# A change to a kernel

A Trainium2 kernel in raw Bass. Each change is traced through the code before it is run; then its result is given, and at the end why.

## The inputs

From the reference program:

~~~python
kernel_name = 'mk_decoder_postln_d1_seqx_r4_c9a954'
~~~

The reference program's inputs, by name, type and shape:

~~~text
x: float32 [32, 128, 512]
ctx_2048: float32 [32, 128, 512]
L0_attn_in_proj_w: float32 [2192, 512]
L0_attn_conv_w: float32 [1152, 4]
L0_attn_conv_b: float32 [1152]
L0_attn_dt_bias: float32 [16]
L0_attn_A_log: float32 [16]
L0_attn_D: float32 [16]
L0_attn_norm_w: float32 [1024]
L0_attn_out_proj_w: float32 [512, 1024]
L0_xattn_Wq: float32 [512, 512]
L0_xattn_bq: float32 [512]
L0_xattn_Wk: float32 [512, 512]
L0_xattn_bk: float32 [512]
L0_xattn_Wv: float32 [512, 512]
L0_xattn_bv: float32 [512]
L0_xattn_Wo: float32 [512, 512]
L0_xattn_bo: float32 [512]
L0_ffn_w_gate: float32 [2048, 512]
L0_ffn_w_up: float32 [2048, 512]
L0_ffn_w_down: float32 [512, 2048]
~~~

## The kernel

This version passes the check below. Parts that the changes do not touch are left out, as marked.

~~~python
from contextlib import ExitStack
import concourse.bass as bass
from concourse import mybir
ALU = mybir.AluOpType
ACT = mybir.ActivationFunctionType
F32 = mybir.dt.float32
F32R = mybir.dt.float32r
BF16 = mybir.dt.bfloat16
AX_X = mybir.AxisListType.X
P = 128
SEQ = 128
GROUP = 4
D = 512
KD = D // P
COLS = GROUP * SEQ
# ... lines 16 to 18 left out
TAPS = 4
HA, DA = 16, 32
FF = 2048
KF = FF // P
MAGIC = 12582912.0
LN_EPS, RMS_EPS, Q_EPS = 1e-5, 1e-6, 1e-5
class Chain:
    def __init__(self, eng, sem, per_group):
        self.eng, self.sem, self.per_group, self.g, self.n = eng, sem, per_group, 0, 0
# ... lines 28 to 50 left out
def mamba_phase(nc, x, x_t, w_in_t, conv_w, conv_b, dt_bias, a_log, d_skip, norm_w, w_out_t, x1):
# ... lines 52 to 64 left out
    FOR_NEXT = ("x", "dtp", "bc", "dt", "bct")
    ctx = ExitStack()
    with ctx:
        def sb(name, shape, dt=F32):
            return ctx.enter_context(nc.sbuf_tensor(name, shape, dt))
        def ps(name, shape):
            return ctx.enter_context(nc.psum_tensor(name, shape, F32))
        def sem(name):
            return ctx.enter_context(nc.semaphore(name))
# ... lines 74 to 83 left out
        ones, scrap, minus_half = (columns[:, i:i + 1] for i in range(3))
# ... lines 85 to 101 left out
        work = [ps(f"work{b}", [P, COLS]) for b in range(4)]
# ... lines 103 to 121 left out
        z_done, bc_taps_done, h_taps_done, gate_done, g_m_done, hdt_done, ss_done, resid_done = (
# ... lines 123 to 262 left out
        def _(act):
# ... lines 264 to 292 left out
            def bc(g, _):
# ... lines 294 to 296 left out
                for i in range(2):
                    act.activation(bc_t[:, i], bank_of[("bc", 0)][i * NS:(i + 1) * NS, :], ACT.Identity, bias=cb_bc[:, i:i + 1],
                                   scale=cw_bc[:, i, TAPS - 1:TAPS]).then_inc(bc_tap, 1)
# ... lines 300 to 307 left out
            def h(g, m):
# ... lines 309 to 314 left out
                act.activation(h_t[:, m], bank_of[("h", m)][:], ACT.Identity, bias=cb_h[:, m:m + 1],
                               scale=cw_h[:, m, TAPS - 1:TAPS]).then_inc(h_tap, 1)
# ... lines 317 to 342 left out
        def _(pe):
# ... lines 344 to 361 left out
            def project(g, kind, n, lo, m=P):
                bank = fill(g, is_last(g) and kind not in FOR_NEXT, kind, n)
# ... lines 364 to 374 left out
            def turn_dt(g, _):
                pe.wait_ge(read["dtp"], g + 1)
                bank = fill(g, False, "dt", 0)
# ... lines 378 to 391 left out
            def segments(g, n):
# ... lines 393 to 403 left out
                bank = fill(g, is_last(g), "cb", j)
                pe.matmul(bank[:, 0:SEQ], bc_t[:, 0, t], bc_t[:, 1, t], start=True, stop=True).then_inc(filled["cb"], 1)
            def turn(g, j):
                if j == 0:
                    pe.wait_ge(h_ready, g * ME + ME)
                for half in range(2):
                    bank = fill(g, is_last(g), "turn", 2 * j + half)
# ... lines 411 to 425 left out
            def square_sum(g, j):
                pe.wait_ge(sq_done, g * GROUP + j + 1)
                bank = fill(g, is_last(g), "ss", j)
# ... lines 429 to 431 left out
            def output(g, j):
# ... lines 433 to 436 left out
                bank = fill(g, is_last(g), "out", j)
# ... lines 438 to 444 left out
        def _(dve):
# ... lines 446 to 448 left out
            def time_steps(g, _):
# ... lines 450 to 466 left out
                own_dt.then_wait(dve.tensor_tensor(a[:], dt[:], bc16(neg_a[:]), ALU.mult))
                own_dt.then_wait(dve.tensor_scalar(a_hi[:].bitcast(F32R), a[:], 1.0, None, ALU.mult))
# ... lines 469 to 479 left out
            def silu(out, t, ready):
                dve.scalar_tensor_tensor(out, t, 1.0, out, ALU.add, ALU.mult).then_inc(ready, 1)
# ... lines 482 to 500 left out
            def gate(g, m):
                dve.wait_ge(gate_tanh, g * ME + m + 1)
                dve.scalar_tensor_tensor(gate_t[:, m], gate_t[:, m], 1.0, bank_of[("gate", m)][:], ALU.add,
                                         ALU.mult).then_inc(gate_done, 1)
            def c_dot_b(g, n):
# ... lines 506 to 510 left out
                dve.tensor_tensor(g_m[:], bank_of[("cb", j)][:, 0:SEQ], upto[:], ALU.mult).then_inc(g_m_done, 1)
            def turn(g, j):
                dve.wait_ge(y_filled1[j % 2], g * 2 + j // 2)
                for half in range(2):
                    wait_filled(dve, g, "turn", 2 * j + half)
                    hh = slice(half * HS // 2, (half + 1) * HS // 2)
                    dve.tensor_tensor(hdt[:, j % 2, hh, :], bank_of[("turn", 2 * j + half)][:].rearrange("p (h c) -> p h c", c=PS),
                                      dt[:, j, hh].unsqueeze(2).to_broadcast([P, HS // 2, PS]), ALU.mult).then_inc(hdt_done, 1)
            def decays(g, j):
                dve.wait_ge(g_m_done, g * GROUP + j + 1)
                for q in range(NQ):
                    dve.wait_ge(exp_done, (g * GROUP + j) * NQ + q + 1)
                    dve.tensor_tensor(decay[:, j % 2, q], decay[:, j % 2, q],
                                      g_m[:].unsqueeze(1).to_broadcast([P, QH, SEQ]), ALU.mult).then_inc(mt_done, 1)
# ... lines 525 to 537 left out
            def mean_square(g, j):
                wait_filled(dve, g, "ss", j)
                dve.wait_ge(resid_done, g * GROUP + j)
                dve.tensor_scalar(rms[:, 0:1], bank_of[("ss", j)][:, 0:1], 0.25 / E, RMS_EPS, ALU.mult, ALU.add).then_inc(ss_done, 1)
            def residual(g, j):
# ... lines 543 to 545 left out
                dve.scalar_tensor_tensor(xr[:, j % 2], bank_of[("out", j)][:], rms[:, 1:2], xr[:, j % 2, :], ALU.mult,
                                         ALU.add).then_inc(resid_done, 1)
                dve.wait_ge(resid_done, g * GROUP + j + 1)
                norm_stats(dve, own, scrap[:], xr[:, j % 2], stats[:], mean_var[:, j % 2]).then_inc(var_done, 1)
            def norm(g, j):
                dve.wait_ge(rstd_done, g * GROUP + j + 1)
                dve.tensor_scalar(xr[:, j % 2], xr[:, j % 2], mean_var[:, j % 2, 0:1], rstd[:, j % 2],
                                  ALU.subtract, ALU.mult).then_inc(x1_done, 1)
# ... lines 554 to 557 left out
            for t in (cw_h, cb_h, cw_bc, cb_bc, norm_col):
                dve.tensor_scalar(t[:], t[:], 0.5, None, ALU.mult).then_inc(halved, 1)
            dve.tensor_scalar(neg_a[:], neg_a[:], -1.0, None, ALU.mult).then_inc(halved, 1)
# ... lines 561 to 563 left out
            for m in range(ME):
                dve.tensor_scalar(w_out[:, m, :], w_out[:, m, :], norm_col[:, m:m + 1], None, ALU.mult).then_inc(w_out_scaled, 1)
# ... lines 566 to 568 left out
def attention_phase(nc, x1, ctx_t, wq_t, bq, wk_t, bk, wv_t, bv, wo_t, bo, x2, ffn):
    n_groups = x1.shape[0] // COLS
    TB = 2
    NB = SEQ // TB
    BQ = NB // 4
    RB = 16 * HA
    OUTSIDE = -1e30
    ctx = ExitStack()
    with ctx:
        def sb(name, shape, dt=F32):
            return ctx.enter_context(nc.sbuf_tensor(name, shape, dt))
        def ps(name, shape):
            return ctx.enter_context(nc.psum_tensor(name, shape, F32))
        def sem(name):
            return ctx.enter_context(nc.semaphore(name))
        w = {k: [sb(f"w_{k}_{part}", [P, KD, D], F32R) for part in ("hi", "lo")] for k in "kvq"}
        x1g, x1_t = sb("x1g", [P, GROUP, D]), [sb(f"x1_t_{part}", [P, KD, COLS], F32R) for part in ("hi", "lo")]
        proj = [sb(f"proj{b}", [P, KD, COLS]) for b in range(2)]
        heads = {"k": sb("heads_k", [P, HA, SEQ])}
        w["o"] = [sb(f"w_o_{part}", [P, KD, D], F32R) for part in ("hi", "lo")]
        bias = {k: sb(f"b_{k}", [P, KD]) for k in "kvq"}
        bo_bc = sb("bo_bc", [P, D])
# ... lines 591 to 595 left out
        xres = sb("xres", [P, GROUP, D])
        heads["v"] = sb("heads_v", [P, HA, SEQ])
        heads["q"] = sb("heads_q", [P, TB, HA, NB])
# ... lines 599 to 601 left out
        top, total, inv = sb("top", [P, NB]), sb("total", [P, NB]), sb("inv", [P, NB])
        attn = sb("attn", [P, HA, SEQ])
        r2 = sb("r2", [P, 2, D])
        stats, mean_var, rstd = sb("stats_b", [P, 6]), sb("mean_var_b", [P, 2, 2]), sb("rstd_b", [P, 2, 1])
        work = [ps(f"workb{b}", [P, COLS]) for b in range(4)]
# ... lines 607 to 613 left out
        consts, mask_ready = sem("consts_b"), sem("mask_ready")
# ... lines 615 to 617 left out
        regrouped = {k: sem(f"{k}_regrouped") for k in "kvq"}
        scores_done, masked, shifted, exped, inv_done, normed, turned, v_turned, pv_done, pv_read = (
            sem(n) for n in ("scores_done", "masked", "shifted", "exped", "inv_done", "normed", "turned", "v_turned",
                             "pv_done", "pv_read"))
        xres_ready, resid_done, var_done, rstd_done, x2_done, dve_own = (
# ... lines 623 to 626 left out
        shares = [(t, 4) for t in (*filled.values(), *evac.values(), masked, shifted, exped, inv_done, normed, turned,
                                   pv_read, resid_done, var_done, rstd_done, x2_done, ctx_hi, ctx_lo, x1_lo, attn_hi, attn_lo)]
        shares += [(t, RB) for t in regrouped.values()]
        shares += [(t, 1) for t in (scores_done, v_turned, pv_done, xres_ready)] + [(dve_own, DVE_STEPS)]
# ... lines 631 to 633 left out
        def split_weight(act, low, k):
            if act is not None:
                act.wait_ge(loaded_wb[k], 16)
            for c in range(KD):
                split(act, low, w[k][0][:, c], w[k][1][:, c], w_raw[k][:, c * D:(c + 1) * D], w_hi_b, w_lo_b,
                      "kvqo".index(k) * KD + c + 1)
        block = ctx.enter_context(nc.Block())
        def groups(eng, step):
            step(1, True, False)
            with eng.Fori(2, n_groups + 1) as g:
# ... lines 644 to 646 left out
        def _(sp):
            for semaphore, share in shares:
                sp.sem_inc(semaphore, share)
            for k, view in (("k", wk_t), ("v", wv_t), ("q", wq_t), ("o", wo_t)):
                sp.dma_start(w_raw[k].rearrange("p (k n) -> p k n", k=KD),
                             view.rearrange("(k p) n -> p k n", p=P)).then_inc(loaded_wb[k], 16)
            with nc.allow_non_contiguous_dma(reason="small per-channel constants"):
                for k, view in (("k", bk), ("v", bv), ("q", bq)):
# ... lines 655 to 664 stand in the diff
                        for j in range(GROUP):
                            to, of = slice(j * DA, (j + 1) * DA), slice(i * DA, (i + 1) * DA)
                            if k == "q":
                                dst, part = heads[k][to].rearrange("d a h b -> d (a h) b")[:, i::4, :], q_parts[of, j]
                            else:
                                dst, part = heads[k][to, i::4, :], src[of, :, j * SEQ:(j + 1) * SEQ]
                            sp.dma_start(dst, part).then_inc(regrouped[k], 16)
                if now:
                    sp.wait_ge(scores_done, g)
                    regroup("k", proj[0])
                    sp.wait_ge(v_turned, g)
                    regroup("v", proj[1])
                if before:
                    sp.wait_ge(pv_read, (g - 1) * 4 + 4)
                    if now:
                        sp.wait_ge(ctx_lo, g * 4 + 4)
                    for j in range(GROUP):
                        for i in range(GROUP):
                            sp.dma_start(raw_t[i * DA:(i + 1) * DA, :, j * SEQ:(j + 1) * SEQ],
                                         attn[j * DA:(j + 1) * DA, i::4, :]).then_inc(attn_arrived[j], 16)
                if now:
                    regroup("q", proj[0])
                if before:
                    for j in range(GROUP):
                        sp.wait_ge(x2_done, (g - 1) * GROUP + j + 1)
                        sp.dma_start(x2.rearrange("(n p) d -> p n d", p=P)[:, bass.ds((g - 2) * GROUP + j, 1), :],
                                     r2[:, j % 2:j % 2 + 1, :]).then_inc(x2_stored[j % 2], 16)
            groups(sp, step)
            for b in range(2):
# ... lines 694 to 699 stand in the diff
            pool.affine_select(out=identb[:], in_=identb[:], compare_op=ALU.not_equal, fill=1.0, base=0,
                               pattern=[[-1, P]], channel_multiplier=1).then_inc(consts, 1)
# ... lines 702 to 704 left out
            def step(g, now, before, more=True):
                if now:
                    pool.wait_ge(filled["t"], g * 4)
                    pool.dma_start(x1g[:], x1.rearrange("(n p) d -> p n d", p=P)[:, bass.ds((g - 1) * GROUP, GROUP), :]).then_inc(loaded_x1, 16)
                if before:
                    p = g - 1
                    pool.wait_ge(resid_done, p * 4)
                    pool.dma_start(xres[:], x1.rearrange("(n p) d -> p n d", p=P)[:, bass.ds((p - 1) * GROUP, GROUP), :]).then_inc(loaded_xres, 16)
                    for r in range(4):
                        b = slice(r * BQ, (r + 1) * BQ)
                        pool.wait_ge(inv_done, p * 4 + r + 1)
                        pool.tensor_tensor(prob[:, b], prob[:, b], inv[:, b].unsqueeze(2).to_broadcast([P, BQ, HA * TB]),
                                           ALU.mult).then_inc(normed, 1)
                    pool.wait_ge(loaded_b, 16 * 4)
                    pool.wait_ge(loaded_xres, p * 16)
                    pool.tensor_tensor(xres[:], xres[:], bo_bc[:].unsqueeze(1).to_broadcast([P, GROUP, D]),
                                       ALU.add).then_inc(xres_ready, 1)
# ... lines 722 to 724 left out
                if now and more:
# ... lines 726 to 734 left out
            pool.wait_ge(consts, 3)
# ... lines 736 to 742 left out
        def _(act):
            split_weight(act, None, "k")
            def step(g, now, before):
                def project(k, m, dst):
                    act.wait_ge(filled[k], g * 4 + m + 1)
                    dst, src = dst[:, m], work[m][:]
                    if k == "q":
                        dst, src = q_out[:, :, :, m, :], src.rearrange("p (j a b) -> p j a b", j=GROUP, a=TB)
                    act.activation(dst, src, ACT.Identity, bias=bias[k][:, m:m + 1]).then_inc(evac[k], 1)
# ... lines 752 to 755 left out
                if now:
# ... lines 757 to 763 left out
                            split_weight(act, None, k)
                        act.wait_ge(loaded_b, 16 * 4)
# ... lines 766 to 779 stand in the diff
                    act.wait_ge(regrouped["v"], g * RB)
                    for m in range(KD):
                        project("v", m, proj[1])
                    act.wait_ge(filled["q"], g * 4)
                    for k in range(KD):
                        act.wait_ge(filled["t"], g * 4 + k + 1)
                        act.activation(x1_t[0][:, k], work[k][:], ACT.Copy).then_inc(evac["t"], 1)
# ... lines 787 to 793 left out
                if now:
                    act.wait_ge(regrouped["k"], g * RB + RB)
                for m in range(KD):
                    if before and m >= 2:
                        attention(2 * m - 4)
                    if now:
# ... lines 800 to 807 stand in the diff
            pe.wait_ge(consts, 3)
            q_blocks = heads["q"][:].rearrange("p a h b -> p (a h) b")
            k_blocks = heads["k"][:].rearrange("p h (a b) -> p a h b", a=TB)
# ... lines 811 to 816 left out
            def step(g, now, before):
                def project(k, src, last, value):
                    for m in range(KD):
                        if last is not None:
                            pe.wait_ge(last, value + m + 1)
                        for c in range(KD):
                            mm = matmul3(pe, work[m][:], [t[:, c, m * P:(m + 1) * P] for t in w[k]],
                                         [t[:, c, :] for t in src], c == 0, c == KD - 1)
                        mm.then_inc(filled[k], 1)
                if now:
                    pe.wait_ge(ctx_lo, g * 4 + 4)
                    if before:
                        pe.wait_ge(resid_done, (g - 2) * 4 + 4)
# ... lines 830 to 836 left out
                    for k in range(KD):
                        pe.wait_ge(evac["v"], g * 4 + k + 1)
# ... lines 839 to 844 stand in the diff
                    pe.wait_ge(turned, (g - 1) * 4 + 4)
                    pe.sem_inc(pairs_begun, 1)
# ... lines 847 to 852 stand in the diff
                        pe.wait_ge(w_lo_b, 4 * KD)
                    project("q", x1_t, x1_lo, g * 4)
                if before:
# ... lines 856 to 861 stand in the diff
                                         [t[:, c, :] for t in w["o"]], c == 0, c == KD - 1)
                        mm.then_inc(filled["o"], 1)
                if now:
                    pe.wait_ge(pv_read, g * 4)
                    pe.wait_ge(regrouped["k"], g * RB + RB)
                    pe.wait_ge(regrouped["q"], g * RB + RB)
# ... lines 868 to 870 left out
                    mm.then_inc(scores_done, 1)
            groups(pe, step)
        @block.vector
        def _(dve):
            dve.wait_ge(consts, 3)
            dve.tensor_reduce(own_half[:], identb[:].rearrange("p (j a h) -> p a j h", a=TB, h=HA), mybir.AxisListType.XY, ALU.add).then_inc(mask_ready, 1)
            dve.wait_ge(mask_ready, 1)
            dve.tensor_scalar(pair_mask[:], own_half[:].unsqueeze(2).to_broadcast([P, TB, HA]), 1.0, -OUTSIDE, ALU.subtract,
                              ALU.mult).then_inc(mask_ready, 1)
# ... lines 880 to 882 left out
            def step(g, now, before):
                p = g - 1
                if now:
# ... lines 886 to 890 left out
                if before:
                    chain = Chain(dve, dve_own, DVE_STEPS)
                    chain.group(p)
                    dve.wait_ge(scores_done, p + 1)
                    dve.wait_ge(turned, p * 4)
                    for r in range(4):
                        b = slice(r * BQ, (r + 1) * BQ)
                        dve.tensor_tensor(prob[:, b], pair[r][:], mask_bc, ALU.add).then_inc(masked, 1)
                        dve.wait_ge(masked, p * 4 + r + 1)
                        chain.then_wait(dve.tensor_reduce(top[:, b], prob[:, b], AX_X, ALU.max))
                        dve.tensor_tensor(prob[:, b], prob[:, b], top[:, b].unsqueeze(2).to_broadcast([P, BQ, HA * TB]),
                                          ALU.subtract).then_inc(shifted, 1)
                    for r in range(4):
# ... lines 904 to 906 left out
                        chain.then_wait(dve.tensor_reduce(total[:, b], prob[:, b], AX_X, ALU.add))
                        dve.reciprocal(inv[:, b], total[:, b]).then_inc(inv_done, 1)
                    dve.wait_ge(pv_done, p)
                    for r in range(4):
# ... lines 911 to 916 stand in the diff
                        split(None, dve, x1_t[0][:, k], x1_t[1][:, k], work[k][:], evac["t"], x1_lo, g * 4 + k + 1)
                    dve.wait_ge(regrouped["v"], g * RB + RB)
                    dve.wait_ge(pv_done, p + 1)
                    dve.transpose(v_rows[:], heads["v"][:].rearrange("p h (a b) -> p b a h", a=TB)).then_inc(v_turned, 1)
                if before:
                    def norm(j):
                        dve.wait_ge(rstd_done, p * GROUP + j + 1)
                        dve.tensor_scalar(r2[:, j % 2, :], r2[:, j % 2], mean_var[:, j % 2, 0:1], rstd[:, j % 2],
                                          ALU.subtract, ALU.mult).then_inc(x2_done, 1)
                    dve.wait_ge(xres_ready, p + 1)
                    for j in range(GROUP):
# ... lines 928 to 930 left out
                        dve.tensor_tensor(r2[:, j % 2], work[j][:], xres[:, j], ALU.add).then_inc(resid_done, 1)
                        dve.wait_ge(resid_done, p * 4 + j + 1)
# ... lines 933 to 938 stand in the diff
class FfnWeights:
    PIECE = 2048
# ... lines 941 to 960 stand in the diff
    LEVELS = 127.0
    ctx = ExitStack()
    with ctx:
        def sb(name, shape, dt=F32):
            return ctx.enter_context(nc.sbuf_tensor(name, shape, dt))
        def ps(name, shape):
            return ctx.enter_context(nc.psum_tensor(name, shape, F32))
        def sem(name):
            return ctx.enter_context(nc.semaphore(name))
        sb("raw_space", [P, 3, 4, ffn.PIECE])
        tern = [sb(f"tern_{k}", [P, 4, ffn.PIECE], BF16) for k in "gud"]
        w_gate = tern[0][:].rearrange("p a b -> p (a b)").rearrange("p (k n) -> p k n", k=KD)
        w_up = tern[1][:].rearrange("p a b -> p (a b)").rearrange("p (k n) -> p k n", k=KD)
        w_down = tern[2][:].rearrange("p a b -> p (a b)").rearrange("p (k n) -> p k n", k=KF)
        raw_gu = [r[:].rearrange("p a b -> p (a b)").rearrange("p (k n) -> p k n", k=KD) for r in ffn.raw[0:2]]
# ... lines 976 to 983 stand in the diff
        sh = sb("sh", [P, 2, 5])
        xv = sb("xv", [P, D])
        xq_t = sb("xq_t", [P, KD, SEQ], BF16)
        gate = sb("gate", [P, 2, 512])
        u, v = sb("u", [P, NF, 512]), sb("v", [P, KF, P])
        hq_t = sb("hq_t", [P, KF, SEQ], BF16)
        r3 = sb("r3", [P, 2, D])
        stats, mean_var, rstd = sb("stats_c", [P, 6]), sb("mean_var_c", [P, 2, 2]), sb("rstd_c", [P, 2, 1])
        out_tile = sb("out_tile", [P, 2, D])
        minus_magic = sb("minus_magic", [P, 1])
        gate_ps = [ps(f"gate_ps{b}", [P, 512]) for b in range(2)]
# ... lines 995 to 1003 stand in the diff
        v_done, turn_filled, hq_done, down_filled = (sem(n) for n in ("v_done", "turn_filled", "hq_done", "down_filled"))
        resid_done, var_done, rstd_done, out_done = (
# ... lines 1006 to 1010 left out
        shares = [(t, T) for t in (xv_done, xturn_filled, xq_done, sx_done, v_done, down_filled, resid_done, var_done,
                                   rstd_done, out_done)]
# ... lines 1013 to 1023 stand in the diff
                step(GROUP + j, 1, j, j == 0, False)
            with eng.Fori(2, n_groups) as g:
# ... lines 1026 to 1031 left out
        def _(sp):
            for semaphore, share in shares:
                sp.sem_inc(semaphore, share)
            with sp.Fori(1, n_groups + 1) as g:
                for j in range(GROUP):
                    sp.wait_ge(resid_done, (g - 1) * GROUP + j + 1)
                    sp.dma_start(x2s[:, j:j + 1, :], x2.rearrange("(n p) d -> p n d", p=P)[:, bass.ds((g - 1) * GROUP + j, 1), :]).then_inc(loaded_x2[j], 16)
# ... lines 1039 to 1056 stand in the diff
                    pool.wait_ge(var_done, n + 1)
                    pool.tensor_tensor(rstd[:, j % 2], mean_var[:, j % 2, 1:2], minus_half_c[:], ALU.pow).then_inc(rstd_done, 1)
                    pool.wait_ge(out_done, n + 1)
                    pool.dma_start(out.rearrange("(n p) d -> p n d", p=P)[:, bass.ds((g - 1) * GROUP + j, 1), :],
                                   out_tile[:, j % 2:j % 2 + 1, :]).then_inc(out_stored[j % 2], 16)
            for b in range(2):
# ... lines 1063 to 1077 stand in the diff
                act.wait_ge(xturn_filled, n + 1)
                act.activation(xq_t[:].rearrange("p k t -> p (k t)"), xturn_ps[:], ACT.Identity, bias=minus_magic[:]).then_inc(xq_done, 1)
            def quantised_h(n, quarters):
                act.wait_ge(down_filled, n)
                for q in quarters:
                    act.wait_ge(turn_filled, n * NF + q + 1)
                    act.activation(hq_t[:, q * 4:q * 4 + 4, :].rearrange("p k t -> p (k t)"), turn_ps[q % 2][:], ACT.Identity,
                                   bias=minus_magic[:]).then_inc(hq_done, 1)
            def step(n, g, j, first, last):
# ... lines 1087 to 1093 stand in the diff
                if not first:
                    quantised_h(n - 1, range(2))
                if not last:
                    quantised_x(n + 1)
# ... lines 1098 to 1112 stand in the diff
                for k in range(KD):
                    mm = pe.transpose(xturn_ps[:, k * P:(k + 1) * P], xv[:, k * P:(k + 1) * P], identc[:])
                mm.then_inc(xturn_filled, 1)
            def turn_v(n, q):
                pe.wait_ge(v_done, n + 1)
                pe.wait_ge(hq_done, n * NF + q - 1)
# ... lines 1119 to 1121 left out
            def down(n, q):
                if q == 0:
                    pe.wait_ge(resid_done, n)
                pe.wait_ge(hq_done, n * NF + q + 1)
                for i in range(4):
                    k = 4 * q + i
                    mm = pe.matmul(down_ps[:], hq_t[:, k, :], w_down[:, k, :], start=(k == 0), stop=(k == KF - 1))
                if q == NF - 1:
                    mm.then_inc(down_filled, 1)
            def finish(n, between):
# ... lines 1132 to 1134 left out
                for q in range(2, NF):
                    turn_v(n, q)
                    down(n, q - 2)
                for q in range(NF - 2, NF):
                    down(n, q)
            def step(n, g, j, first, last):
                pe.wait_ge(xq_done, n + 1)
# ... lines 1142 to 1148 stand in the diff
                    mm.then_inc(gate_filled, 1)
                    pe.wait_ge(u_done, n * NF + f - 1)
# ... lines 1151 to 1153 left out
                def next_x():
                    if not last:
# ... lines 1156 to 1180 stand in the diff
                s = sx[:, j % 2]
                dve.wait_ge(loaded_x2[j], g * 16 + 16)
                own.then_wait(dve.tensor_reduce(s[:, 0:1], x2s[:, j], AX_X, ALU.max, apply_absolute_value=True))
                own.then_wait(dve.tensor_scalar(s[:, 1:2], s[:, 0:1], Q_EPS, 1.0 / LEVELS, ALU.max, ALU.mult))
                own.then_wait(dve.reciprocal(s[:, 2:3], s[:, 1:2]))
                dve.wait_ge(xturn_filled, n)
                dve.tensor_scalar(xv[:], x2s[:, j], s[:, 2:3], MAGIC, ALU.mult, ALU.add).then_inc(xv_done, 1)
                dve.wait_ge(sig_done, (n - 1) * NF)
                dve.tensor_scalar(s[:, 3:5], w_scale[:, 0:2], s[:, 1:2], None, ALU.mult).then_inc(sx_done, 1)
                own.end()
            def quantise_h(n, j):
# ... lines 1192 to 1194 left out
                own.then_wait(dve.tensor_reduce(s[:, 0:1], u[:].rearrange("p f c -> p (f c)"), AX_X, ALU.max,
                                                apply_absolute_value=True))
                own.then_wait(dve.tensor_scalar(s[:, 0:1], s[:, 0:1], t[:, 4:5], Q_EPS, ALU.mult, ALU.max))
                own.then_wait(dve.tensor_scalar(s[:, 1:2], s[:, 0:1], 1.0 / LEVELS, None, ALU.mult))
                own.then_wait(dve.reciprocal(s[:, 2:3], s[:, 1:2]))
                own.then_wait(dve.tensor_scalar(s[:, 3:4], s[:, 2:3], t[:, 4:5], None, ALU.mult))
                dve.wait_ge(turn_filled, n * NF)
                dve.tensor_scalar(v[:].rearrange("p a b -> p (a b)"), u[:].rearrange("p f c -> p (f c)"), s[:, 3:4], MAGIC,
                                  ALU.mult, ALU.add).then_inc(v_done, 1)
                own.then_wait(dve.tensor_scalar(s[:, 4:5], s[:, 1:2], w_scale[:, 2:3], None, ALU.mult))
                own.end()
            def residual(n, j):
# ... lines 1207 to 1210 left out
                dve.scalar_tensor_tensor(r3[:, j % 2], down_ps[:], sh[:, j % 2, 4:5], x2s[:, j], ALU.mult, ALU.add).then_inc(resid_done, 1)
                dve.wait_ge(resid_done, n + 1)
                norm_stats(dve, own, scrap[:], r3[:, j % 2], stats[:], mean_var[:, j % 2]).then_inc(var_done, 1)
                own.end()
            def norm(n, g, j):
# ... lines 1216 to 1219 left out
                dve.tensor_scalar(out_tile[:, j % 2, :], r3[:, j % 2], mean_var[:, j % 2, 0:1], rstd[:, j % 2],
                                  ALU.subtract, ALU.mult).then_inc(out_done, 1)
            def step(n, g, j, first, last):
# ... lines 1223 to 1229 stand in the diff
                    dve.tensor_tensor(u[:, f], gate[:, f % 2], up_ps[f % 2][:], ALU.mult).then_inc(u_done, 1)
                    if f == 0 and not last:
                        quantise_x(n + 1, g if j < GROUP - 1 else g + 1, (j + 1) % GROUP)
                    if f == 1 and begun:
                        residual(n - 2, (j + 2) % GROUP)
                    if f == 2 and begun:
# ... lines 1236 to 1247 stand in the diff
        "ctx_2048_t", "L0_xattn_Wq_t", "L0_xattn_bq", "L0_xattn_Wk_t", "L0_xattn_bk", "L0_xattn_Wv_t", "L0_xattn_bv",
        "L0_xattn_Wo_t", "L0_xattn_bo", "L0_ffn_w_gate_t", "L0_ffn_w_up_t", "L0_ffn_w_down_t"]
def decoder_layer(nc, *args):
    mamba_ins, attn_ins, ffn_ins, out = args[0:10], args[10:19], args[19:22], args[22]
    tokens = mamba_ins[0].shape[0]
    x1 = nc.dram_tensor("x1", [tokens, D], F32, kind="Internal").ap()
    x2 = nc.dram_tensor("x2", [tokens, D], F32, kind="Internal").ap()
    mamba_phase(nc, *mamba_ins, x1)
    with ExitStack() as stack:
        ffn = FfnWeights(nc, stack, *ffn_ins)
        attention_phase(nc, x1, *attn_ins, x2, ffn)
        ffn_phase(nc, x2, ffn, out)
def kernel(**inputs):
# ... lines 1261 to 1266 left out
    for n in ("x", "ctx_2048"):
        full[n] = full[n].reshape(-1, D)
# ... lines 1269 to 1281 left out
~~~

## The check

Each version is built for the chip and then run in the instruction-level simulator with its race detector on. The run must end, and the outputs must be finite and agree with the reference within bounds. A version can fail by a data race, a semaphore race, a deadlock, NaN or inf, wrong values, a read of memory that it has not written, or a refusal by the build. The simulator fills memory that was never written with NaN and refuses most reads of bytes that still belong to an earlier tile.

## Change 1, to the kernel above

~~~diff
--- before.py
+++ after.py
@@ -655,10 +655,6 @@
                     sp.dma_start(bias[k][:], view.rearrange("(m p) -> p m", p=P)).then_inc(loaded_b, 16)
                 sp.dma_start(bo_bc[:], bo.partition_broadcast(P)).then_inc(loaded_b, 16)
             def step(g, now, before):
-                if not now:
-                    sp.wait_ge(scores_done, g)
-                    sp.wait_ge(v_turned, g)
-                    ffn.load(sp)
                 def regroup(k, src):
                     sp.wait_ge(evac[k], g * 4 + 4)
                     for i in range(GROUP):
@@ -694,6 +690,7 @@
                 sp.wait_ge(x2_stored[b], (n_groups + 1) * 32)
         @block.gpsimd
         def _(pool):
+            pool.memset(ffn.ones[:], 1.0).then_inc(ffn.ones_set, 1)
             pool.memset(minus_half_b[:], -0.5).then_inc(consts, 1)
             pool.memset(identb[:], 0.0).then_inc(consts, 1)
             pool.wait_ge(consts, 2)
@@ -766,14 +763,23 @@
                     act.wait_ge(regrouped["q"], g * RB)
                     for m in range(2):
                         project("k", m, proj[0])
+                magnitudes = heads["v"][:].rearrange("p h s -> p (h s)")
+                if not now:
+                    act.wait_ge(regrouped["q"], g * RB)
+                    ffn.load(act, 0)
+                    ffn.load(act, 1)
+                    act.wait_ge(scores_done, g)
+                    act.wait_ge(v_turned, g)
+                    ffn.load(act, 2)
+                    ffn.sum_magnitudes(act, 0, magnitudes)
                 if before:
                     for r in range(4):
                         b = slice(r * BQ, (r + 1) * BQ)
                         act.wait_ge(shifted, (g - 1) * 4 + r + 1)
                         act.activation(prob[:, b], prob[:, b], ACT.Exp).then_inc(exped, 1)
                 if not now:
-                    for i in range(2):
-                        ffn.sum_magnitudes(act, i, heads["q"][:].rearrange("p a h b -> p (a h b)"))
+                    for i in (1, 2):
+                        ffn.sum_magnitudes(act, i, magnitudes)
                 if now:
                     for m in range(2, KD):
                         project("k", m, proj[0])
@@ -800,8 +806,6 @@
                         project("q", m, proj[0])
                     if before and m >= 2:
                         attention(2 * m - 3)
-                if not now:
-                    ffn.sum_magnitudes(act, 2, heads["q"][:].rearrange("p a h b -> p (a h b)"))
             groups(act, step)
         @block.tensor
         def _(pe):
@@ -839,6 +843,9 @@
                         for j in range(GROUP):
                             mm = pe.transpose(work[k][:, j * SEQ:(j + 1) * SEQ], x1g[:, j, k * P:(k + 1) * P], identb[:])
                         mm.then_inc(filled["t"], 1)
+                if not now:
+                    pe.wait_ge(resid_done, (g - 2) * 4 + 4)
+                    ffn.total(pe, 0, work[0][:, 0:4])
                 if before:
                     pe.wait_ge(masked, (g - 1) * 4 + 4)
                     pe.wait_ge(v_turned, (g - 1) + 1)
@@ -847,6 +854,9 @@
                     for rows, r, i, b in blocks():
                         mm = pe.matmul(pair[r][rows, i, :], v_rows[rows, b, :], prob_t[rows, b, :], start=True, stop=True)
                     mm.then_inc(pv_done, 1)
+                if not now:
+                    for i in (1, 2):
+                        ffn.total(pe, i, work[i][:, 0:4])
                 if now:
                     pe.wait_ge(x1_lo, g * 4 + 4)
                     if not before:
@@ -856,6 +866,8 @@
                     for j in range(GROUP):
                         if now:
                             pe.wait_ge(evac["q"], g * 4 + j + 1)
+                        else:
+                            pe.wait_ge(ffn.scales, 9)
                         pe.wait_ge(attn_lo, (g - 1) * 4 + j + 1)
                         for c in range(KD):
                             mm = matmul3(pe, work[j][:], [t[:, c, j * SEQ:(j + 1) * SEQ] for t in in_t],
@@ -911,6 +923,14 @@
                         b = slice(r * BQ, (r + 1) * BQ)
                         dve.wait_ge(normed, p * 4 + r + 1)
                         dve.transpose(prob_t[:, b], prob[:, b]).then_inc(turned, 1)
+                if not now:
+                    ffn.scale(dve, 0, work[0][:, 0:4])
+                    for a in range(4):
+                        ffn.round(dve, 0, a)
+                    for i in (1, 2):
+                        ffn.scale(dve, i, work[i][:, 0:4])
+                    for a in range(4):
+                        ffn.round(dve, 1, a)
                 if now:
                     dve.wait_ge(filled["q"], g * 4)
                     for k in range(KD):
@@ -933,6 +953,8 @@
                         norm_stats(dve, chain, scrap[:], r2[:, j % 2], stats[:], mean_var[:, j % 2]).then_inc(var_done, 1)
                         if j >= 1:
                             norm(j - 1)
+                        if not now:
+                            ffn.round(dve, 2, j)
                     norm(GROUP - 1)
                     chain.end()
             groups(dve, step)
@@ -941,20 +963,40 @@
     def __init__(self, nc, stack, wg_t, wu_t, wd_t):
         self.views = (wg_t, wu_t, wd_t)
         self.abs_sum = stack.enter_context(nc.sbuf_tensor("abs_sum", [P, 3, 4], F32))
+        self.ones, self.scale_of, self.inv_of = (stack.enter_context(nc.sbuf_tensor(n, [P, w], F32)) for n, w in
+                                                 (("ones_sq", P), ("w_scale", 3), ("w_inv", 3)))
         self.loaded = [stack.enter_context(nc.semaphore(f"loaded_{k}")) for k in "gud"]
-        self.summed = stack.enter_context(nc.semaphore("summed"))
+        self.ones_set, self.summed, self.totals, self.scales, self.clipped, self.rounded = (
+            stack.enter_context(nc.semaphore(n)) for n in ("ones_set", "summed", "totals", "scales", "clipped", "rounded"))
         with ExitStack() as first:
             self.raw = [first.enter_context(nc.sbuf_tensor(f"raw_{k}", [P, 4, self.PIECE], F32)) for k in "gud"]
-    def load(self, sp):
-        for raw, view, loaded, n in zip(self.raw, self.views, self.loaded, (KD, KD, KF)):
-            sp.dma_start(raw[:].rearrange("p a b -> p (a b)").rearrange("p (k n) -> p k n", k=n),
-                         view.rearrange("(k p) n -> p k n", p=P)).then_inc(loaded, 16)
+    def load(self, eng, i):
+        eng.dma_start(self.raw[i][:].rearrange("p a b -> p (a b)").rearrange("p (k n) -> p k n", k=(KD, KD, KF)[i]),
+                      self.views[i].rearrange("(k p) n -> p k n", p=P)).then_inc(self.loaded[i], 16)
     def sum_magnitudes(self, act, i, magnitudes):
         act.wait_ge(self.loaded[i], 16)
         for a in range(4):
             if i + a:
                 act.wait_ge(self.summed, 4 * i + a)
             act.activation(magnitudes, self.raw[i][:, a], ACT.Abs, accum_out=self.abs_sum[:, i, a:a + 1]).then_inc(self.summed, 1)
+    def total(self, pe, i, bank):
+        pe.wait_ge(self.ones_set, 1)
+        pe.wait_ge(self.summed, 4 * i + 4)
+        pe.matmul(bank, self.ones[:], self.abs_sum[:, i], start=True, stop=True).then_inc(self.totals, 1)
+    def scale(self, dve, i, bank):
+        s = self.scale_of[:, i:i + 1]
+        dve.wait_ge(self.totals, i + 1)
+        dve.tensor_reduce(s, bank, AX_X, ALU.add).then_inc(self.scales, 1)
+        dve.wait_ge(self.scales, 3 * i + 1)
+        dve.tensor_scalar(s, s, 1.0 / (D * FF), Q_EPS, ALU.mult, ALU.add).then_inc(self.scales, 1)
+        dve.wait_ge(self.scales, 3 * i + 2)
+        dve.reciprocal(self.inv_of[:, i:i + 1], s).then_inc(self.scales, 1)
+        dve.wait_ge(self.scales, 3 * i + 3)
+    def round(self, dve, i, a):
+        piece = self.raw[i][:, a]
+        dve.tensor_scalar(piece, piece, self.inv_of[:, i:i + 1], 1.0, ALU.mult, ALU.min).then_inc(self.clipped, 1)
+        dve.wait_ge(self.clipped, 4 * i + a + 1)
+        dve.tensor_scalar(piece, piece, -1.0, MAGIC, ALU.max, ALU.add).then_inc(self.rounded, 1)
 def ffn_phase(nc, x2, ffn, out):
     n_groups = x2.shape[0] // COLS
     NF = FF // 512
@@ -976,8 +1018,7 @@
         gu_pieces = [[(r[:, :, f * 512:(f + 1) * 512], t[:, :, f * 512:(f + 1) * 512]) for r, t in zip(raw_gu, (w_gate, w_up))]
                      for f in range(NF)]
         down_pieces = [(ffn.raw[2][:, a], tern[2][:, a]) for a in range(4)]
-        ones_sq = sb("ones_sq", [P, P])
-        w_scale, w_inv = sb("w_scale", [P, 3]), sb("w_inv", [P, 3])
+        w_scale = ffn.scale_of
         identc, minus_half_c, scrap = sb("identc", [P, P]), sb("minus_half_c", [P, 1]), sb("scrap_c", [P, 1])
         x2s = sb("x2s", [P, GROUP, D])
         sx = sb("sx", [P, 2, 5])
@@ -995,9 +1036,8 @@
         up_ps = [ps(f"up_ps{b}", [P, 512]) for b in range(2)]
         turn_ps = [ps(f"turn_ps{b}", [P, 512]) for b in range(2)]
         xturn_ps, down_ps = ps("xturn_ps", [P, 512]), ps("down_ps", [P, D])
-        consts, totals, scales = sem("consts_c"), sem("totals"), sem("scales")
-        clipped, shifted, ternary = sem("clipped"), sem("shifted_w"), sem("ternary")
-        down_clipped, down_shifted = sem("down_clipped"), sem("down_shifted")
+        consts = sem("consts_c")
+        ternary_a, ternary_b = sem("ternary_a"), sem("ternary_b")
         loaded_x2 = [sem(f"loaded_x2_{j}") for j in range(GROUP)]
         xv_done, xturn_filled, xq_done, sx_done = (sem(n) for n in ("xv_done", "xturn_filled", "xq_done", "sx_done"))
         gate_filled, up_filled, sig_done, u_done = (sem(n) for n in ("gate_filled", "up_filled", "sig_done", "u_done"))
@@ -1013,11 +1053,6 @@
         shares += [(t, T * NF) for t in (gate_filled, up_filled, sig_done, u_done, turn_filled, hq_done)]
         shares += [(x_own, T * DVE_X), (u_own, T * DVE_U), (r_own, T * DVE_R)]
         shares += [(t, 16) for t in loaded_x2]
-        def clip(eng, piece, i, done):
-            eng.tensor_scalar(piece, piece, w_inv[:, i:i + 1], 1.0, ALU.mult, ALU.min).then_inc(done, 1)
-        def shift(eng, piece, clip_done, n, done):
-            eng.wait_ge(clip_done, n)
-            eng.tensor_scalar(piece, piece, -1.0, MAGIC, ALU.max, ALU.add).then_inc(done, 1)
         block = ctx.enter_context(nc.Block())
         def tiles(eng, step, end):
             for j in range(GROUP):
@@ -1039,18 +1074,12 @@
         @block.gpsimd
         def _(pool):
             pool.memset(minus_half_c[:], -0.5).then_inc(consts, 1)
-            pool.memset(ones_sq[:], 1.0).then_inc(consts, 1)
             pool.memset(minus_magic[:], -MAGIC).then_inc(consts, 1)
             pool.memset(identc[:], 0.0).then_inc(consts, 1)
-            pool.wait_ge(consts, 4)
+            pool.wait_ge(consts, 3)
             pool.affine_select(out=identc[:], in_=identc[:], compare_op=ALU.not_equal, fill=1.0, base=0,
                                pattern=[[-1, P]], channel_multiplier=1).then_inc(consts, 1)
-            pool.wait_ge(consts, 5)
-            pool.wait_ge(scales, 3)
-            for a in range(4):
-                clip(pool, down_pieces[a][0], 2, down_clipped)
-            for a in range(4):
-                shift(pool, down_pieces[a][0], down_clipped, a + 1, down_shifted)
+            pool.wait_ge(consts, 4)
             with pool.Fori(1, n_groups + 1) as g:
                 for j in range(GROUP):
                     n = g * GROUP + j
@@ -1063,15 +1092,10 @@
                 pool.wait_ge(out_stored[b], n_groups * 32)
         @block.scalar
         def _(act):
-            act.wait_ge(consts, 5)
-            def ternary_gu(f):
-                for i, (r, t) in enumerate(gu_pieces[f]):
-                    act.wait_ge(shifted, 2 * f + i + 1)
-                    act.activation(t, r, ACT.Identity, bias=minus_magic[:]).then_inc(ternary, 1)
-            def ternary_down():
-                for a, (r, t) in enumerate(down_pieces):
-                    act.wait_ge(down_shifted, a + 1)
-                    act.activation(t, r, ACT.Identity, bias=minus_magic[:]).then_inc(ternary, 1)
+            act.wait_ge(consts, 4)
+            act.wait_ge(ffn.rounded, 12)
+            def ternary(piece):
+                act.activation(piece[1], piece[0], ACT.Identity, bias=minus_magic[:]).then_inc(ternary_a, 1)
             def quantised_x(n):
                 act.wait_ge(gate_filled, n * NF)
                 act.wait_ge(up_filled, n * NF)
@@ -1087,7 +1111,7 @@
                 act.wait_ge(sx_done, n + 1)
                 for f in range(NF):
                     if first and f + 1 < NF:
-                        ternary_gu(f + 1)
+                        ternary(gu_pieces[f + 1][0])
                     act.wait_ge(gate_filled, n * NF + f + 1)
                     act.wait_ge(u_done, n * NF + f - 1)
                     act.activation(gate[:, f % 2], gate_ps[f % 2][:], ACT.Sigmoid, scale=sx[:, j % 2, 3:4]).then_inc(sig_done, 1)
@@ -1098,15 +1122,14 @@
                 if not first:
                     quantised_h(n - 1, range(2, NF))
                 else:
-                    ternary_down()
+                    for piece in down_pieces[0::2]:
+                        ternary(piece)
+            ternary(gu_pieces[0][0])
             quantised_x(GROUP)
-            ternary_gu(0)
             tiles(act, step, lambda n: quantised_h(n - 1, range(NF)))
         @block.tensor
         def _(pe):
-            pe.wait_ge(consts, 5)
-            pe.wait_ge(ffn.summed, 12)
-            pe.matmul(down_ps[:, 0:12], ones_sq[:], ffn.abs_sum[:].rearrange("p i a -> p (i a)"), start=True, stop=True).then_inc(totals, 1)
+            pe.wait_ge(consts, 4)
             def turn_x(n):
                 pe.wait_ge(xv_done, n + 1)
                 pe.wait_ge(xq_done, n)
@@ -1142,7 +1165,8 @@
                 for f in range(NF):
                     cols = slice(f * 512, (f + 1) * 512)
                     if first:
-                        pe.wait_ge(ternary, 2 * f + 2)
+                        pe.wait_ge(ternary_a, f + 1)
+                        pe.wait_ge(ternary_b, f + 1)
                     pe.wait_ge(sig_done, n * NF + f - 1)
                     for k in range(KD):
                         mm = pe.matmul(gate_ps[f % 2][:], xq_t[:, k, :], w_gate[:, k, cols], start=(k == 0), stop=(k == KD - 1))
@@ -1156,25 +1180,17 @@
                         turn_x(n + 1)
                 if first:
                     next_x()
-                    pe.wait_ge(ternary, 12)
+                    pe.wait_ge(ternary_a, NF + 2)
+                    pe.wait_ge(ternary_b, NF + 2)
                 else:
                     finish(n - 1, next_x)
             turn_x(GROUP)
             tiles(pe, step, lambda n: finish(n - 1, lambda: None))
         @block.vector
         def _(dve):
-            dve.wait_ge(totals, 1)
-            dve.tensor_reduce(w_scale[:], down_ps[:, 0:12].rearrange("p (i a) -> p i a", a=4), AX_X, ALU.add).then_inc(scales, 1)
-            dve.wait_ge(scales, 1)
-            dve.tensor_scalar(w_scale[:], w_scale[:], 1.0 / (D * FF), Q_EPS, ALU.mult, ALU.add).then_inc(scales, 1)
-            dve.wait_ge(scales, 2)
-            dve.reciprocal(w_inv[:], w_scale[:]).then_inc(scales, 1)
-            dve.wait_ge(scales, 3)
-            def quantise_gu(f):
-                for i in range(2):
-                    clip(dve, gu_pieces[f][i][0], i, clipped)
-                for i in range(2):
-                    shift(dve, gu_pieces[f][i][0], clipped, 2 * f + i + 1, shifted)
+            dve.wait_ge(ffn.rounded, 12)
+            def ternary(piece):
+                dve.tensor_scalar(piece[1], piece[0], -MAGIC, None, ALU.add).then_inc(ternary_b, 1)
             def quantise_x(n, g, j):
                 own = Chain(dve, x_own, DVE_X)
                 own.group(n)
@@ -1223,7 +1239,7 @@
                 begun = not isinstance(n, int) or n >= GROUP + 2
                 for f in range(NF):
                     if first and f + 1 < NF:
-                        quantise_gu(f + 1)
+                        ternary(gu_pieces[f + 1][1])
                     dve.wait_ge(sig_done, n * NF + f + 1)
                     dve.wait_ge(up_filled, n * NF + f + 1)
                     dve.wait_ge(v_done, n)
@@ -1236,12 +1252,15 @@
                         norm(n - 2, g if j >= 2 else g - 1, (j + 2) % GROUP)
                 dve.wait_ge(u_done, n * NF + NF)
                 quantise_h(n, j)
+                if first:
+                    for piece in down_pieces[1::2]:
+                        ternary(piece)
             def end(n):
                 for j in (GROUP - 2, GROUP - 1):
                     residual(n - GROUP + j, j)
                     norm(n - GROUP + j, n_groups, j)
             quantise_x(GROUP, 1, 0)
-            quantise_gu(0)
+            ternary(gu_pieces[0][1])
             tiles(dve, step, end)
 _INS = ["x", "x_t", "L0_attn_in_proj_w_t", "L0_attn_conv_w", "L0_attn_conv_b", "L0_attn_dt_bias", "L0_attn_A_log",
         "L0_attn_D", "L0_attn_norm_w", "L0_attn_out_proj_w_t",
~~~

### Trace

1. The diff in order.
- sp: the block issuing all three weight loads at the closing step goes.
- pool: memset of `ffn.ones` with `ones_set`.
- act: loads 0, 1, 2 and `sum_magnitudes(0)` before Exp, sums 1 and 2 after; scratch moves from `heads["q"]` to `heads["v"]`; the late sum 2 goes.
- PE: `total(0)` on `work[0]`, `total(1,2)` on `work[1]`, `work[2]`; output projection waits `scales` 9.
- dve: `scale` for i=0, 1, 2 and `round` for i=0, 1; `round(2, j)` in the residual loop.
- `FfnWeights`: new `ones_sq`, `w_scale`, `w_inv`, five more semaphores.
- ffn phase: consts 5 to 4, pool and dve clip/shift removed, `ternary_a` on act, `ternary_b` on dve.

2. Address map. `raw` is allocated and released before the attention buffers, so they overlay. Each `raw[i]` is 4*2048*4 = 32 KiB. Attention order: w_k hi/lo, w_v hi/lo (0-32 KiB, `raw[0]`); w_q hi/lo, x1g, x1_t hi (32-64, `raw[1]`); x1_t lo, proj0, proj1, heads_k (64-96, `raw[2]`). `w_o` and everything later lies above.

3. Are loads 0 and 1 too early, since they no longer wait for `scores_done`? Closing step g = N+1. `act.wait_ge(regrouped["q"], g * RB)`: share RB, so (N+1)*RB means group N's q DMAs all landed. Each followed sp's wait on `evac["q"]`, which followed act's `filled["q"]` waits. The Trainium skill (TensorE) says matmuls complete in program order, so the k and v projections and the transposes from x1g, earlier on PE than q, are finished. x1_t hi is also read by dve's split, but PE waited `x1_lo` g*4+4 before q. `raw[0]` and `raw[1]` have no live reader. Closed.

4. Load 2 covers x1_t lo, proj and heads_k. It follows `scores_done` g (share 1, group N gives N+1), behind which PE waited for regrouped k and q; and `v_turned` g, behind which dve waited for regrouped v. So proj0, proj1 and heads_k are done with.

5. Scratch in `heads["v"]`: 16*128 = 2048 fp32, equal to one piece. Its last reader is `dve.transpose(v_rows...)` with `v_turned`, awaited before the first Abs. Consecutive writes are separated: `summed` 1,2,3 inside i=0, then 4 for i=1,a=0, up to 11. Whether a left-out line aliases this buffer is not visible. `accum_out` goes to distinct columns.

6. Can act's new waits block the Exp that others need? `scores_done` and `v_turned` come from PE's and dve's step N, which precede their step N+1 work. PE's step N needs `pv_read` g*4, group N-1's, whose work belongs to step N. `loaded[0]` depends only on its own DMA. After that Exp waits `shifted`, which dve reaches through masks and maxima without act. No cycle.

7. PE `total(0)`: does it overwrite a bank still being read? It waits `resid_done` (g-2)*4+4 = (N-1)*4+4. Share 4, group N-1's four residuals bring exactly that; they are the last readers of `work[0..3]`, following the q evacuations through `evac["q"]`. The same wait covers `work[1]` and `work[2]`. If N were 1 the count is met by the share, yet PE's scores had waited for regrouped q. `ones` is written by pool under `ones_set` 1; `abs_sum[:, 0]` by act under `summed` 4. Operands are [128,128] and [128,4], both fp32 in SBUF, output fp32 in PSUM: legal.

8. Cycle through PE and dve. dve order: mask/subtract, sum and reciprocal, four `turned`, then `scale(0)` waiting `totals` 1. PE gives that before its `masked` wait, needing only `summed` 4. PE then waits `masked`, `v_turned`, `turned`, all issued by dve before its new block, and does pv. `total(1)` waits `summed` 8 and `total(2)` 12; act supplies them after Exp. dve meanwhile rounds i=0 and waits `totals` 2, 3. PE waits `scales` 9 before the output projection; dve reaches 9 without the output projection. Nothing loops.

9. PSUM banks. dve reduces `work[0]` while PE writes pair banks; reduces `work[1]` while PE may write `work[2]`: different banks. The output projection into `work[0]` follows `scales` 9, after the third reduce (7). No collision by the skill's bank-and-quadrant rule (PSUM page).

10. `scale`: counts 3i+1, 3i+2, 3i+3 give 1..9 in order 0,1,2. The in-place `s` op and the reciprocal each wait on the preceding op, answering the skill's warning (VectorE page) that the automatic DRAIN after each op does not make same-engine reads safe. `round`: `clipped` 4i+a+1 runs 1..12 in execution order 0, 1, then 2 with a=j=0..3. Overwriting `raw[i]` follows act's Abs reads through `summed`, PE, `totals`. `Chain` counts in `dve_own` are untouched, since these methods use their own semaphores.

11. Values: the total of four columns over ones is the sum over 128 partitions, times 1/(D*FF) plus Q_EPS, as formerly. Clip, max -1, add MAGIC are the same operations.

12. ffn phase: who protects raw data and scales? act and dve wait `rounded` 12. `raw_space` covers the overlay, and `w_scale`, `ones_sq` lie outside. consts: three memsets, affine_select gives 4; every printed wait is 3 on pool before the select, 4 afterwards. dve lost its transitive consts ordering through `totals`; its printed lines read neither `identc`, `minus_magic` nor `minus_half_c`. Closed on the printed lines.

13. Ternary counts, NF=4. act: 1 before the tiles, f=0,1,2 bring 2,3,4, down pieces 0 and 2 bring 6. dve: likewise, down pieces 1 and 3, to 6. PE waits f+1 = 1..4 on both, then NF+2 = 6. Together the halves cover gate (index 0), up (index 1) and all four down pieces. `-MAGIC` added gives exactly -1, 0, 1, exact in bf16.

14. Could the down pieces deadlock? PE in the first tile runs `next_x` before waiting 6. act's `quantised_x(n+1)` needs that transpose and precedes its down pieces; dve's `quantise_x(n+1)` at f=0 feeds it. dve's down pieces follow `quantise_h(n)`, whose printed wait `turn_filled` n*NF is covered by the share at n=GROUP. `finish` comes only in the next tile. No stop.

15. Space and semaphores: about 536 bytes move from the ffn phase to persist through attention; small, and the total cannot be formed from printed lines. Five extra semaphores live during attention.

16. Every suspicion closes. The riskiest new access is the early write of `raw[0]`/`raw[1]` over the projection weights and x1_t hi, closed by `act.wait_ge(regrouped["q"], g * RB)`; next is `total` into `work`, closed by the `resid_done` wait. The forecast is a pass, with residual doubt in left-out aliases and attention space.

Verdict before the run: it passes the check (chance of passing: 85 in 100).

### Result

The version passed the check.

## Why change 1 passed

A near version failed with a data race:

~~~text
PsumBankConflict: PSUM bank conflict (core 0): PE WRITE(workb0) and the earlier DVE READ(workb0) both use PSUM bank 0, partitions 0-31, and nothing orders them: the earlier instruction is DVE instruction #1589 and engine PE is only synchronized with DVE instructions through #1588.
Prior Instruction I-5364 : DVE TensorTensor wait:S[o_filled_b]>=R[DVE_tmp_5264] out=[dt.float32@r2_set:[[1024, 128], [1, 512]]] in=[dt.float32@workb0_set:[[512, 128], [1, 512]], dt.float32@xres_set:[[2048, 128], [1, 512]]] op=AluOpType.add  update:S[resid_done_b]++1
[cut]
~~~

From that version to this one:

~~~diff
--- before.py
+++ after.py
@@ -845,4 +845,5 @@
                         mm.then_inc(filled["t"], 1)
                 if not now:
+                    pe.wait_ge(resid_done, (g - 2) * 4 + 4)
                     ffn.total(pe, 0, work[0][:, 0:4])
                 if before:
~~~

The place most easily broken is the first new PE write, `ffn.total(pe, 0, work[0][:, 0:4])`. In the step before, dve still reads that bank in `dve.tensor_tensor(r2[:, j % 2], work[j][:], xres[:, j], ALU.add)`.

`total` itself waits only for `ones_set` 1 and `summed` 4. Behind `summed` 4, act waited for `scores_done` and `v_turned`. On dve, `v_turned` is raised just before the residual loop of the same step, so this chain stops short of the residuals.

The closing line is `pe.wait_ge(resid_done, (g - 2) * 4 + 4)`. With N groups and g = N+1 it asks for 4N. The share of 4 plus four increments per group reaches 4N only at group N-1's fourth residual.

The near version lacks this line. Its message names PE WRITE(workb0) against DVE #1589, an add reading `workb0` that updates `resid_done_b`, with PE synchronised only through #1588, likely the `v_turned` transpose. The message gives the rule: both touch one PSUM bank and partitions 0-31, and nothing orders them. The Trainium skill's PSUM page likewise asks for semaphores by bank and quadrant.

The same wait, earlier on PE, covers the residual reads before totals 1 and 2 in `work[1]` and `work[2]`.

On a chip. No chip run of this version is shown, and a pass in the simulator leaves that open.

The trace in hindsight. Step 7 decided it: it asked whether `work[0]` still had a reader and recounted `resid_done` correctly to (N-1)*4+4. It did not note that `summed` 4 alone ends at `v_turned`, before the residuals.

Step 8 is false in "needing only `summed` 4": `total` also waits `ones_set` 1, and `resid_done` 4N stands before it. Both are met without the later PE work, so no cycle follows.

Step 5 left an alias of `heads["v"]` open, step 14 rested on the unprinted T in the `turn_filled` share, and step 15 left space and semaphores open. The pass settles these for the build and the simulator.

To carry over. When a matmul is added that borrows a PSUM bank from a pipelined loop, follow its existing waits back and check that they reach the bank's last reader on the other engine, not merely an instruction just before it.
